# A change to a kernel

A Trainium2 kernel in Tile for eight cores. Each change is traced through the code before it is run; then its result is given, and at the end why.

## The inputs

From the reference program:

~~~python
kernel_name = 'mk_seq_preln_d1_jaxref_r4_aba6a8'
~~~

The reference program's inputs, by name, type and shape, before any split over the cores:

~~~text
L0_attn_x: bfloat16 [8, 1024, 256]
L0_attn_gamma: bfloat16 [256]
L0_attn_Wq: bfloat16 [256, 1024]
L0_attn_Wkv: bfloat16 [256, 2048]
L0_attn_W_bilinear: bfloat16 [16, 64, 64]
L0_attn_Wo: bfloat16 [1024, 256]
L0_ffn_ln1_g: bfloat16 [256]
L0_ffn_ln1_b: bfloat16 [256]
L0_ffn_w1: bfloat16 [1024, 256]
L0_ffn_b1: bfloat16 [1024]
L0_ffn_ln2_g: bfloat16 [1024]
L0_ffn_ln2_b: bfloat16 [1024]
L0_ffn_w2: bfloat16 [256, 1024]
L0_ffn_b2: bfloat16 [256]
~~~

## The kernel

This version passes the check below.

~~~python
import numpy as np
import concourse.bass as bass
import concourse.tile as tile
from concourse import mybir
FP32 = mybir.dt.float32
FP16 = mybir.dt.float16
BF16 = mybir.dt.bfloat16
ACT = mybir.ActivationFunctionType
ALU = mybir.AluOpType
AX = mybir.AxisListType
N = 1024
DIM = 256
NT = 8
NP = 8
EPS = 1e-5
def input_shard_spec():
    return {"L0_attn_x": (("core_a", "core_b", "hbm"), None, None)}
def _tables():
    d = 64
    theta = (1.0 / np.float32(10000.0) ** (np.arange(0, d, 2, dtype=np.float32) / np.float32(d))).astype(np.float32)
    fr = np.arange(N, dtype=np.float32)[:, None] * theta[None, :]
    emb = np.concatenate([fr, fr], axis=-1).astype(np.float32)
    c, s = np.cos(emb).T, np.sin(emb).T
    idx = np.arange(64)
    sgn = np.where(idx % 2 == 0, -1.0, 1.0)[:, None]
    cos2 = np.concatenate([c, c], 0)
    sin_signed = np.concatenate([s * sgn] * 2, 0)
    sin_partner = np.concatenate([s[idx ^ 1] * -sgn] * 2, 0)
    perm = (np.arange(128)[None, :] * 8 + np.arange(8)[:, None]).reshape(-1)
    tab = np.stack([cos2, sin_signed, sin_partner], 1)[:, :, perm].astype(np.float16)
    return tab
def kernel(tc, ins, outs):
    nc = tc.nc
    I = {k[3:]: v[tuple(slice(None) for _ in v.shape)] for k, v in ins.items()}
    out = outs[0]
    tab_np = _tables()
    tab_d = nc.inline_tensor(tab_np, name="rope_tab")
    eye_d = nc.inline_tensor(np.eye(128, dtype=np.float16), name="eye16")
    from contextlib import ExitStack
    with ExitStack() as st:
        cp = st.enter_context(tc.sbuf_pool(name="const", bufs=1))
        wp = st.enter_context(tc.sbuf_pool(name="work", bufs=2))
        dp = st.enter_context(tc.tile_pool(name="dram", bufs=1, space=bass.MemoryType.DRAM))
        psS = st.enter_context(tc.psum_pool(name="psS", bufs=3))
        psM = st.enter_context(tc.psum_pool(name="psM", bufs=2))
        held = [0]
        used = [0]
        def mtile(shape, dt=FP32):
            return psM.tile(shape, dt, name="m", tag="m")
        ET = mybir.EngineType
        st.enter_context(tc.manual_schedule(engines={ET.PE, ET.DVE, ET.Activation, ET.Pool, ET.SP}))
        x_sb = cp.tile([128, NT, DIM], BF16, name="x_sb")
        xv = I["attn_x"][0].rearrange("(p t) d -> p t d", p=128)
        wq = cp.tile([128, 2, 1024], BF16, name="wq")
        wkv = cp.tile([128, 2, 2048], BF16, name="wkv")
        wkv_v = I["attn_Wkv"].rearrange("(c p) n -> p c n", p=128)
        ident = cp.tile([128, 128], FP16, name="ident")
        identb = cp.tile([128, 128], BF16, name="identb")
        vecs = cp.tile([128, 6, 2], BF16, name="vecs")
        tab = cp.tile([128, 3, 1024], FP16, name="tab")
        bd = cp.tile([128, NP, 128], BF16, name="bd")
        bdp = cp.tile([128, NP, 128], BF16, name="bdp")
        wo = cp.tile([128, 8, DIM], BF16, name="wo")
        b1row = cp.tile([128, 1024], BF16, name="b1row")
        onerow = cp.tile([128, 512], BF16, name="onerow")
        hv = cp.tile([128, 3, 8], BF16, name="hv")
        b2bc = cp.tile([128, DIM], BF16, name="b2bc")
        wt = wp.tile([128, 2, 8, DIM], BF16, name="g", tag="g", bufs=1)
        wz = wp.tile([128, 2, 8, DIM], BF16, name="gq", tag="gq", bufs=1)
        w1t = wt[:, 0].rearrange("p a b -> p (a b)")
        w2t = wt[:, 1].rearrange("p a b -> p (a b)")
        neg = wz[:, 0].rearrange("p a b -> p (a b)")
        nc.sync.dma_start(out=x_sb[:, 0:4], in_=xv[:, 0:4])
        nc.scalar.dma_start(out=x_sb[:, 4:8], in_=xv[:, 4:8])
        nc.gpsimd.dma_start(out=ident[:], in_=eye_d[:, :])
        nc.vector.memset(bd[:], 0.0)
        nc.vector.memset(bdp[:], 0.0)
        nc.gpsimd.dma_start(out=vecs[:, 0, :], in_=I["attn_gamma"].rearrange("(c p) -> p c", p=128), allow_slow_non_contiguous=True)
        nc.sync.dma_start(out=wkv[:, :, 0:1024], in_=wkv_v[:, :, 0:1024])
        nc.scalar.dma_start(out=wq[:], in_=I["attn_Wq"].rearrange("(c p) n -> p c n", p=128))
        nc.sync.dma_start(out=tab[:], in_=tab_d[:, :, :])
        W = I["attn_W_bilinear"]
        for par in range(2):
            o = 64 * par
            wv_ = W[par::2].rearrange("q d e -> d q e")
            (nc.sync if par else nc.scalar).dma_start(out=bd[o:o + 64, :, o:o + 64], in_=wv_)
            (nc.sync if par else nc.scalar).dma_start(out=bdp[o:o + 64:2, :, o:o + 64], in_=wv_[1::2])
            (nc.sync if par else nc.scalar).dma_start(out=bdp[o + 1:o + 64:2, :, o:o + 64], in_=wv_[0::2])
        def late_loads():
            nc.sync.dma_start_transpose(out=w1t.rearrange("p (a b) -> p a b", a=2), in_=I["ffn_w1"])
            nc.sync.dma_start_transpose(out=wt[:, 1], in_=I["ffn_w2"])
        def late_loads2():
            nc.gpsimd.dma_start(out=wkv[:, :, 1024:2048], in_=wkv_v[:, :, 1024:2048])
            nc.gpsimd.dma_start(out=hv[:, 1, :], in_=I["ffn_ln2_g"].rearrange("(c p) -> p c", p=128), allow_slow_non_contiguous=True)
            nc.gpsimd.dma_start(out=hv[:, 2, :], in_=I["ffn_ln2_b"].rearrange("(c p) -> p c", p=128), allow_slow_non_contiguous=True)
            nc.gpsimd.dma_start(out=vecs[:, 1, :], in_=I["ffn_ln1_g"].rearrange("(c p) -> p c", p=128), allow_slow_non_contiguous=True)
            nc.gpsimd.dma_start(out=vecs[:, 2, :], in_=I["ffn_ln1_b"].rearrange("(c p) -> p c", p=128), allow_slow_non_contiguous=True)
            nc.gpsimd.memset(b1row[:], 0.0)
            nc.gpsimd.dma_start(out=b1row[0:1, :], in_=I["ffn_b1"].rearrange("(o n) -> o n", o=1))
            nc.gpsimd.dma_start(out=b2bc[:], in_=I["ffn_b2"].partition_broadcast(128))
            nc.gpsimd.dma_start(out=wo[:], in_=I["attn_Wo"].rearrange("(c p) n -> p c n", p=128))
        st6 = cp.tile([128, NT, 6], FP32, name="st6")
        mv = cp.tile([128, NT, 2], FP32, name="mv")
        rr = cp.tile([128, NT], FP32, name="rr")
        xnT = cp.tile([128, 2, N], FP16, name="xnT")
        xh = cp.tile([128, NT, DIM], FP16, name="xh")
        gam = cp.tile([128, 2], FP32, name="gam")
        nc.gpsimd.tensor_copy(out=identb[:], in_=ident[:])
        mhalf = cp.tile([128, NT], FP32, name="mhalf")
        nc.gpsimd.memset(mhalf[:], -0.5)
        nc.gpsimd.tensor_copy(out=gam[:], in_=vecs[:, 0, :])
        def double_rstd(r, var, n):
            nc.gpsimd.tensor_scalar(out=r, in0=var, scalar1=1.0 + EPS, scalar2=EPS * EPS, op0=ALU.mult, op1=ALU.add)
            nc.gpsimd.tensor_tensor(out=r, in0=r, in1=mhalf[:, 0:n], op=ALU.pow)
        for h in range(2):
            for t in range(4 * h, 4 * h + 4):
                nc.vector.bn_stats(out=st6[:, t, :], in_=x_sb[:, t, :])
                nc.vector.bn_aggr(out=mv[:, t, :], in_=st6[:, t, :])
            double_rstd(rr[:, 4 * h:4 * h + 4], mv[:, 4 * h:4 * h + 4, 1], 4)
        for h in range(2):
            for t in range(4 * h, 4 * h + 4):
                nc.vector.tensor_scalar(out=xh[:, t, :], in0=x_sb[:, t, :], scalar1=mv[:, t, 0:1],
                                        scalar2=rr[:, t:t + 1], op0=ALU.subtract, op1=ALU.mult)
            for c in range(2):
                pt = mtile([128, 512], FP16)
                for i in range(4):
                    t = 4 * h + i
                    nc.tensor.transpose(out=pt[:, i * 128:(i + 1) * 128], in_=xh[:, t, c * 128:(c + 1) * 128], identity=ident[:])
                if c == 0:
                    nc.vector.tensor_scalar(out=xnT[:, c, h * 512:(h + 1) * 512], in0=pt[:], scalar1=gam[:, c:c + 1], scalar2=None, op0=ALU.mult)
                else:
                    nc.scalar.activation(out=xnT[:, c, h * 512:(h + 1) * 512], in_=pt[:], func=ACT.Copy, scale=gam[:, c:c + 1])
        kt = cp.tile([128, NP, N], FP16, name="kt")
        va = cp.tile([128, NT, 16, 65], FP16, name="va")
        qzt = cp.tile([128, NP, 2, 512], FP16, name="qz")
        qz = [qzt[:, p] for p in range(NP)]
        nc.gpsimd.memset(qzt[64:128, :, 0, :], 0.0)
        nc.gpsimd.memset(qzt[0:64, :, 1, :], 0.0)
        nc.gpsimd.memset(va[:, :, :, 64:65], 1.0)
        def g_k(p):
            kraw = wp.tile([128, N], FP16, name="kraw")
            for j in range(2):
                while held[0] or used[0]:
                    yield
                ps = mtile([128, 512])
                used[0] = 1
                for c in range(2):
                    nc.tensor.matmul(ps[:], wkv[:, c, p * 128:(p + 1) * 128], xnT[:, c, j * 512:(j + 1) * 512], start=c == 0, stop=c == 1)
                nc.scalar.copy(out=kraw[:, j * 512:(j + 1) * 512], in_=ps[:])
                yield
            kc = wp.tile([128, N], FP16, name="kc")
            ks = wp.tile([128, N], FP16, name="ks")
            for j in range(2):
                s = slice(j * 512, (j + 1) * 512)
                e = nc.vector if p == 0 else nc.gpsimd
                e.tensor_tensor(out=kc[:, s], in0=kraw[:, s], in1=tab[:, 0, s], op=ALU.mult)
                e.tensor_tensor(out=ks[:, s], in0=kraw[:, s], in1=tab[:, 2, s], op=ALU.mult)
            yield
            yield
            yield
            for j in range(2):
                while held[0] or used[0]:
                    yield
                ps = mtile([128, 512])
                used[0] = 1
                nc.tensor.matmul(ps[:], bd[:, p, :], kc[:, j * 512:(j + 1) * 512], start=True, stop=False)
                nc.tensor.matmul(ps[:], bdp[:, p, :], ks[:, j * 512:(j + 1) * 512], start=False, stop=True)
                nc.scalar.mul(out=kt[:, p, j * 512:(j + 1) * 512], in_=ps[:], mul=0.125)
                yield
        def g_v(p):
            for tb in range(2):
                while held[0] or used[0]:
                    yield
                ps = mtile([128, 4, 128])
                used[0] = 1
                for i in range(4):
                    t = tb * 4 + i
                    for c in range(2):
                        nc.tensor.matmul(ps[:, i, :], xnT[:, c, t * 128:(t + 1) * 128],
                                         wkv[:, c, 1024 + p * 128:1024 + (p + 1) * 128], start=c == 0, stop=c == 1)
                nc.scalar.copy(out=va[:, tb * 4:(tb + 1) * 4, 2 * p:2 * p + 2, 0:64],
                               in_=ps[:].rearrange("p i (h d) -> p i h d", h=2))
                yield
        def g_q(p, half):
            o = half * 512
            while held[0] or used[0]:
                yield
            ps = mtile([128, 512])
            used[0] = 1
            for c in range(2):
                nc.tensor.matmul(ps[:], wq[:, c, p * 128:(p + 1) * 128], xnT[:, c, o:o + 512], start=c == 0, stop=c == 1)
            qraw = wp.tile([128, 512], FP16, name="qraw", bufs=3)
            nc.scalar.copy(out=qraw[:], in_=ps[:])
            yield
            qsw = wp.tile([128, 512], FP16, name="qsw", bufs=3)
            nc.sync.dma_start(out=qsw[0:128:2, :], in_=qraw[1:128:2, :])
            nc.sync.dma_start(out=qsw[1:128:2, :], in_=qraw[0:128:2, :])
            qa = wp.tile([128, 512], FP16, name="qa", bufs=3)
            eq = nc.vector if (p, half) == (0, 0) else nc.gpsimd
            eq.tensor_tensor(out=qa[:], in0=qraw[:], in1=tab[:, 0, o:o + 512], op=ALU.mult)
            yield
            yield
            yield
            yield
            yield
            qb = wp.tile([128, 512], FP16, name="qb")
            eq.tensor_tensor(out=qb[:], in0=qsw[:], in1=tab[:, 1, o:o + 512], op=ALU.mult)
            yield
            yield
            yield
            yield
            for par in range(2):
                s = slice(64 * par, 64 * par + 64)
                nc.vector.tensor_tensor(out=qz[p][s, par, :], in0=qa[s, :], in1=qb[s, :], op=ALU.add)
            yield
        w1q = cp.tile([128, 2, 1024], BF16, name="w1q")
        gp = cp.tile([128, 8, 256], FP16, name="gp")
        g1s = cp.tile([128, 2, 2], FP32, name="g1s")
        dbc = cp.tile([128, DIM], FP32, name="dbc")
        sc = cp.tile([128, 8], FP32, name="sc")
        ones_bf = cp.tile([128, 1], BF16, name="ones_bf")
        ones16c = cp.tile([128, 1], FP16, name="ones16c")
        onesf = wp.tile([128, 256], FP32, name="onesf", tag="x1")
        ones16 = cp.tile([128, 128], FP16, name="ones16")
        ab = cp.tile([128, 2], FP32, name="ab")
        mn = cp.tile([128, 2], FP32, name="mn")
        g2f = cp.tile([128, 8, 1], FP32, name="g2f")
        def g_prep():
            nc.gpsimd.memset(ones_bf[:], 1.0 / 1024)
            nc.gpsimd.memset(ones16c[:], 1.0 / 1024)
            nc.gpsimd.memset(onesf[:], 1.0)
            nc.gpsimd.memset(ones16[:], 1.0 / 1024)
            nc.gpsimd.memset(onerow[:], 1.0)
            nc.gpsimd.tensor_copy(out=g2f[:, :, 0], in_=hv[:, 1, :])
            bb = wp.tile([128, 8, 128], BF16, name="bb", tag="aT")
            nc.gpsimd.tensor_copy(out=bb[:], in_=hv[:, 2, :].unsqueeze(2).to_broadcast([128, 8, 128]))
            while held[0] or used[0]:
                yield
            pm = mtile([128, 2])
            used[0] = 1
            held[0] = 1
            nc.tensor.matmul(pm[:], onesf[:, 0:128], ab[:], start=True, stop=True)
            yield
            nc.vector.tensor_scalar(out=mn[:], in0=pm[:], scalar1=1.0 / (1024 * 256), scalar2=EPS, op0=ALU.mult, op1=ALU.max)
            held[0] = 0
            nc.vector.reciprocal(out=sc[:, 0:2], in_=mn[:])
            nc.vector.reciprocal(out=sc[:, 2:4], in_=sc[:, 0:2])
            yield
            nc.gpsimd.tensor_scalar(out=sc[:, 4:5], in0=sc[:, 1:2], scalar1=sc[:, 1:2], scalar2=-1.0, op0=ALU.mult, op1=ALU.mult)
            nc.gpsimd.tensor_scalar(out=sc[:, 5:6], in0=sc[:, 4:5], scalar1=-EPS, scalar2=None, op0=ALU.mult)
            nc.gpsimd.tensor_scalar(out=g1s[:, 0, :], in0=vecs[:, 1, :], scalar1=sc[:, 2:3], scalar2=None, op0=ALU.mult)
            nc.gpsimd.tensor_scalar(out=g1s[:, 1, :], in0=vecs[:, 2, :], scalar1=sc[:, 2:3], scalar2=None, op0=ALU.mult)
            for src, dst, k in ((w2t, wz[:, 1].rearrange("p a b -> p (a b)"), 1),
                                (w1t, w1q[:].rearrange("p a b -> p (a b)"), 0)):
                nc.vector.tensor_scalar(out=neg, in0=src, scalar1=sc[:, k:k + 1], scalar2=-0.5, op0=ALU.mult, op1=ALU.is_lt)
                yield
                nc.vector.tensor_scalar(out=dst, in0=src, scalar1=sc[:, k:k + 1], scalar2=0.5, op0=ALU.mult, op1=ALU.is_gt)
                yield
                nc.vector.tensor_tensor(out=dst, in0=dst, in1=neg, op=ALU.subtract)
                yield
            w2q = wz[:, 1]
            g2 = xh
            for c in range(8):
                nc.vector.tensor_scalar(out=g2[:, c, :], in0=w2q[:, c, :], scalar1=g2f[:, c, :], scalar2=None, op0=ALU.mult)
                if c % 4 == 3:
                    yield
            yield
            while held[0] or used[0]:
                yield
            pc = mtile([128, DIM])
            used[0] = 1
            held[0] = 1
            for c in range(8):
                nc.tensor.matmul(pc[:], ones16[:], g2[:, c, :], start=c == 0, stop=c == 7)
            yield
            csum = wp.tile([128, DIM], FP16, name="csum", tag="qraw", bufs=3)
            nc.vector.tensor_copy(out=csum[:], in_=pc[:])
            held[0] = 0
            yield
            for c in range(8):
                nc.vector.tensor_tensor(out=gp[:, c, 0:DIM], in0=g2[:, c, :], in1=csum[:], op=ALU.subtract)
                if c % 2 == 1:
                    yield
            while held[0] or used[0]:
                yield
            pd = mtile([128, DIM])
            used[0] = 1
            held[0] = 1
            for c in range(8):
                nc.tensor.matmul(pd[:], bb[:, c, :], w2q[:, c, :], start=c == 0, stop=c == 7)
            yield
            nc.vector.scalar_tensor_tensor(out=dbc[:], in0=pd[:], scalar=sc[:, 3:4], in1=b2bc[:], op0=ALU.mult, op1=ALU.add)
            held[0] = 0
            yield
        SENDS = ((0, 4), (4, 6), (6, 7), (7, 8))
        every = [dp.tile([8, 128, t1 - t0, DIM], BF16, name=f"every{t0}") for t0, t1 in SENDS]
        obuf = cp.tile([128, NT, DIM], BF16, name="obuf")
        x1d = {}
        posted = set()
        out_ready = set()
        normed = set()
        def g_post(t, attn, hslot, hTt):
            aT = wp.tile([128, 8, 128], FP16, name="aT", tag="aT")
            nc.sync.dma_start_transpose(out=aT[:], in_=attn)
            yield
            yield
            yield
            yield
            while held[0] or used[0]:
                yield
            py = mtile([128, DIM])
            held[0] = 1
            used[0] = 1
            for c in range(8):
                nc.tensor.matmul(py[:], aT[:, c, :], wo[:, c, :], start=c == 0, stop=False)
            nc.tensor.matmul(py[:], identb[:], x_sb[:, t, :], start=False, stop=True)
            yield
            x1 = wp.tile([128, DIM], FP32, name="x1")
            nc.scalar.copy(out=x1[:], in_=py[:])
            held[0] = 0
            yield
            s6 = wp.tile([128, 6], FP32, name="s6")
            m2 = wp.tile([128, 2], FP32, name="m2")
            r2 = wp.tile([128, 2], FP32, name="r2")
            nc.vector.bn_stats(out=s6[:], in_=x1[:])
            nc.vector.bn_aggr(out=m2[:], in_=s6[:])
            double_rstd(r2[:, 0:1], m2[:, 1:2], 1)
            nc.gpsimd.tensor_scalar(out=r2[:, 1:2], in0=m2[:, 0:1], scalar1=r2[:, 0:1], scalar2=-1.0, op0=ALU.mult, op1=ALU.mult)
            yield
            xd = wp.tile([128, DIM], FP32, name="xd", bufs=5)
            nc.gpsimd.tensor_tensor(out=xd[:], in0=x1[:], in1=dbc[:], op=ALU.add)
            x1d[t] = xd
            yield
            xh1 = wp.tile([128, DIM], FP16, name="xh1")
            nc.scalar.activation(out=xh1[:], in_=x1[:], func=ACT.Identity, scale=r2[:, 0:1], bias=r2[:, 1:2])
            yield
            while held[0] or used[0]:
                yield
            pt = mtile([128, 2, 128], FP16)
            used[0] = 1
            for c in range(2):
                nc.tensor.transpose(out=pt[:, c, :], in_=xh1[:, c * 128:(c + 1) * 128], identity=ident[:])
            for c in range(2):
                o = hTt[:, c, hslot * 128:(hslot + 1) * 128]
                nc.scalar.activation(out=o, in_=pt[:, c, :], func=ACT.Identity,
                                     scale=g1s[:, 0, c:c + 1], bias=g1s[:, 1, c:c + 1])
            posted.add(t)
            yield
        def up(S, hTs, hcs, n):
            for i, hc in enumerate(hcs):
                o = S[:, i * n:(i + 1) * n]
                for c in range(2):
                    nc.tensor.matmul(o, w1q[:, c, hc * 128:(hc + 1) * 128], hTs[:, c], start=c == 0, stop=False)
                nc.tensor.matmul(o, b1row[:, hc * 128:(hc + 1) * 128], onerow[:, 0:n], start=False, stop=True)
        bursts = []
        def g_ffn(tiles, hTt):
            n = 128 * len(tiles)
            while not posted.issuperset(tiles):
                yield
            g = wp.tile([128, 8, 512], FP16, name="g", tag="g", bufs=1)
            gq = wp.tile([128, 8, 512], BF16, name="gq", tag="gq", bufs=1)
            def burst():
                k = 1024 // n
                for h in range(0, 8, k):
                    S = psS.tile([128, N], FP32, name="S", tag="S")
                    up(S, hTt[:, :, 0:n], range(h, h + k), n)
                    nc.scalar.activation(out=g[:, h:h + k, 0:n], in_=S[:].rearrange("p (k n) -> p k n", k=k), func=ACT.Gelu)
                    for hc in range(h, h + k):
                        nc.gpsimd.tensor_tensor(out=gq[:, hc, 0:n], in0=g[:, hc, 0:n], in1=g[:, hc, 0:n], op=ALU.mult)
            bursts.append(burst)
            for _ in range(3 + len(tiles)):
                yield
            for i, t in enumerate(tiles):
                s = slice(i * 128, (i + 1) * 128)
                while held[0] or used[0]:
                    yield
                pq = mtile([128, 2])
                held[0] = 1
                used[0] = 1
                for hc in range(8):
                    nc.tensor.matmul(pq[:, 0:1], g[:, hc, s], ones16c[:], start=hc == 0, stop=hc == 7)
                for hc in range(8):
                    nc.tensor.matmul(pq[:, 1:2], gq[:, hc, s], ones_bf[:], start=hc == 0, stop=hc == 7)
                yield
                q = wp.tile([128, 4], FP32, name="q4")
                nc.scalar.copy(out=q[:, 0:2], in_=pq[:])
                held[0] = 0
                nc.gpsimd.tensor_tensor(out=q[:, 2:3], in0=q[:, 0:1], in1=q[:, 0:1], op=ALU.mult)
                nc.gpsimd.tensor_tensor(out=q[:, 2:3], in0=q[:, 2:3], in1=q[:, 1:2], op=ALU.subtract)
                nc.gpsimd.tensor_scalar(out=q[:, 1:2], in0=q[:, 2:3], scalar1=sc[:, 4:5], scalar2=sc[:, 5:6], op0=ALU.mult, op1=ALU.add)
                nc.gpsimd.tensor_tensor(out=q[:, 3:4], in0=q[:, 1:2], in1=mhalf[:, 0:1], op=ALU.pow)
                while held[0] or used[0]:
                    yield
                po = mtile([128, 256])
                held[0] = 1
                used[0] = 1
                for hc in range(8):
                    nc.tensor.matmul(po[:], g[:, hc, s], gp[:, hc, :], start=hc == 0, stop=hc == 7)
                yield
                nc.vector.scalar_tensor_tensor(out=obuf[:, t, :], in0=po[:], scalar=q[:, 3:4], in1=x1d[t][:], op0=ALU.mult, op1=ALU.add)
                held[0] = 0
                out_ready.add(t)
                yield
        attA = cp.tile([128, 4, 1024], FP16, name="attA")
        attn = {t: cp.tile([128, 1024], FP16, name=f"attn{t}") for t in range(4, 6)}
        for t in range(4):
            attn[t] = attA[:, t]
        attn[6], attn[7] = attA[:, 0], attA[:, 1]
        hA = cp.tile([128, 2, 512], FP16, name="hA")
        hB = cp.tile([128, 2, 512], FP16, name="hB")
        units = [(p, t) for p in range(NP) for t in range(4)] + [(p, t) for t in range(4, 8) for p in range(NP)]
        LAG = 5
        starts = {}
        deadline = {}
        def at(slot, gen, due=None):
            starts.setdefault(slot, []).append(gen)
            deadline[gen] = slot if due is None else due
        gk = {p: g_k(p) for p in range(NP)}
        gq_ = {(p, h): g_q(p, h) for p in range(NP) for h in range(2)}
        gv = {p: g_v(p) for p in range(NP)}
        for p in range(NP):
            b = 8 * p
            at(max(b - 18, 0), gk[p], b - 4)
            at(max(b - 20, 0), gq_[p, 0], b - 6)
            at(max(b - 6, 0), gv[p], b + 6)
            at(36 + 4 * p, gq_[p, 1], 40 + 4 * p)
        at(10, g_prep(), 0)
        for i in range(4):
            at(2 * LAG + 4 * ((28 + i) // 2 + 1) + 1 + 2 * (i % 2), g_post(i, attn[i][:] if i >= 4 else attn[i], i, hA))
        at(86, g_ffn([0, 1, 2, 3], hA))
        for i in range(4, 6):
            at(2 * LAG + 4 * (4 * i + 4) + 1, g_post(i, attn[i][:], i - 4, hB))
        Pt, PTs, Ss, Os = {}, {}, {}, {}
        def finish(g):
            if g in active:
                active.remove(g)
            used[0] = 0
            for _ in g:
                used[0] = 0
        def qk(s):
            p, t = units[s // 2]
            if s % 2 == 0:
                finish(gk[p])
                finish(gq_[p, t // 4])
            par, tl = s % 2, t % 4
            S = psS.tile([128, N], FP32, name="S", tag="S")
            Ss[s] = S
            for j in range(2):
                nc.tensor.matmul(S[:, j * 512:(j + 1) * 512], qz[p][:, par, tl * 128:(tl + 1) * 128],
                                 kt[:, p, j * 512:(j + 1) * 512], start=True, stop=True)
        nms = {}
        def soft_max(s):
            nm = nms[s] = wp.tile([128, 1], FP32, name="nm", bufs=6)
            nc.vector.tensor_reduce(out=nm[:], in_=Ss[s][:], axis=AX.X, op=ALU.max, negate=True)
        def soft_exp(s):
            u, par = s // 2, s % 2
            if par == 0:
                Pt[u] = wp.tile([128, 2, N], FP16, name="P", tag="P", bufs=3)
            P, S = Pt[u], Ss.pop(s)
            nc.scalar.activation(out=P[:, par, :], in_=S[:], func=ACT.Exp, bias=nms.pop(s)[:, 0:1])
            if u == 63:
                if par == 0:
                    PTs[u] = wp.tile([128, 16, 128], FP16, name="PT", tag="PT", bufs=6)
                nc.sync.dma_start_transpose(out=PTs[u][:, 8 * par:8 * par + 8, :], in_=P[:, par, :])
            elif par == 1:
                PTs[u] = wp.tile([128, 16, 128], FP16, name="PT", tag="PT", bufs=6)
                nc.sync.dma_start_transpose(out=PTs[u][:], in_=P[:].rearrange("p a n -> p (a n)"))
        def pv(s):
            u, par = s // 2, s % 2
            p, t = units[u]
            if par == 0 and u % 2 == 0:
                Os[u // 2] = mtile([128, 2, 2, 65])
            PT, O = PTs[u], Os[u // 2]
            for c in range(8):
                nc.tensor.matmul(O[:, u % 2, par, :], PT[:, par * 8 + c, :], va[:, c, 2 * p + par, :], start=c == 0, stop=c == 7)
            if par == 1:
                PTs.pop(u)
        rcs = {}
        def norm_r(w):
            rcs[w] = wp.tile([128, 2, 2, 1], FP32, name="rc", bufs=3)
            nc.vector.reciprocal(out=rcs[w][:], in_=Os[w][:, :, :, 64:65])
        def norm_m(w):
            O = Os.pop(w)
            rc = rcs.pop(w)
            (p, t), (p2, t2) = units[2 * w], units[2 * w + 1]
            if t == t2:
                nc.vector.tensor_tensor(out=attn[t][:, p * 128:(p + 2) * 128].rearrange("p (a h d) -> p a h d", a=2, h=2),
                                        in0=O[:, :, :, 0:64], in1=rc[:].to_broadcast([128, 2, 2, 64]), op=ALU.mult)
            else:
                nc.vector.tensor_tensor(out=attA[:, t:t + 2, p * 128:(p + 1) * 128].rearrange("p a (h d) -> p a h d", h=2),
                                        in0=O[:, :, :, 0:64], in1=rc[:].to_broadcast([128, 2, 2, 64]), op=ALU.mult)
            for v in (2 * w, 2 * w + 1):
                normed.add(units[v])
        active = []
        k0, q0 = gk[0], gq_[0, 0]
        def step(g):
            used[0] = 0
            next(g)
        step(q0)
        step(k0)
        step(k0)
        step(k0)
        step(q0)
        late_loads()
        late_loads2()
        step(k0)
        step(k0)
        step(k0)
        step(k0)
        junk = wz[:, 1].rearrange("p a b -> p (a b)")
        for _ in range(5):
            step(q0)
        for k in range(2):
            nc.scalar.activation(out=junk, in_=wt[:, k].rearrange("p a b -> p (a b)"), func=ACT.Abs, accum_out=ab[:, k:k + 1])
        finish(q0)
        finish(k0)
        qk(0)
        qk(1)
        for g, n in ((gq_[1, 0], 1), (gk[1], 3), (gq_[1, 0], 1)):
            for _ in range(n):
                step(g)
        active.extend((gq_[1, 0], gk[1]))
        def slot(s):
            used[0] = 0
            w = (s - 2 * LAG) // 4 - 1
            due = (s - 2 * LAG) % 4 == 0 and w >= 0
            soft_max(s)
            if due:
                norm_r(w)
            active.extend(g for g in starts.pop(s, []) if g not in active)
            for g in sorted(active, key=lambda g: deadline.get(g, 0)):
                try:
                    next(g)
                except StopIteration:
                    active.remove(g)
            if due:
                norm_m(w)
            soft_exp(s)
            while bursts:
                bursts.pop(0)()
            if s + 2 < 128:
                qk(s + 2)
            if 0 <= s - 2 * LAG < 128:
                pv(s - 2 * LAG)
        ov = out.rearrange("b (p t) d -> b p t d", p=128)
        is0 = nc.sync.partition_id() == 0
        groups = [list(range(8))]
        def send(cc, sem, k):
            t0, t1 = SENDS[k]
            e = every[k]
            inc = cc.remote_dma_broadcast_einops(e[:].rearrange("r p t d -> r p (t d)"), obuf[:, t0:t1, :].rearrange("p t d -> p (t d)"),
                                                 remote_sem=sem, repeat="R p f -> S R p f")
            cc.wait_inc(sem, inc, acquire=[e[:]])
        def store(k, r=slice(0, 8)):
            t0, t1 = SENDS[k]
            nc.sync.dma_start(out=ov[r, :, t0:t1, :], in_=every[k][r], cond=is0)
        storesA = list(range(8))
        def g_storeA():
            while storesA:
                r = storesA.pop()
                store(0, slice(r, r + 1))
                yield
                yield
        ffn45 = g_ffn([4, 5], hB)
        for s in range(128):
            if s >= 112 and ffn45 is not None and posted.issuperset((4, 5)):
                with tc.collective(replica_groups=groups, shared_outs=[every[0][:]], sems=1) as cc:
                    send(cc, cc.sems[0], 0)
                active.append(ffn45)
                ffn45 = None
                gst = g_storeA()
                at(s + 4, gst)
            slot(s)
        assert ffn45 is None and not starts
        active.remove(gst)
        for g in list(active):
            finish(g)
        for r in storesA:
            store(0, slice(r, r + 1))
        def post_ln(t, py):
            x1 = wp.tile([128, DIM], FP32, name="x1")
            nc.vector.tensor_tensor(out=x1[:], in0=py, in1=x_sb[:, t, :], op=ALU.add)
            s6 = wp.tile([128, 6], FP32, name="s6")
            m2 = wp.tile([128, 2], FP32, name="m2")
            r2 = wp.tile([128, 1], FP32, name="r2")
            nc.vector.bn_stats(out=s6[:], in_=x1[:])
            nc.vector.bn_aggr(out=m2[:], in_=s6[:])
            double_rstd(r2[:], m2[:, 1:2], 1)
            return x1, m2, r2
        def post_xh(t, x1, m2, r2):
            xh1 = wp.tile([128, DIM], FP16, name="xh1")
            nc.vector.tensor_scalar(out=xh1[:], in0=x1[:], scalar1=m2[:, 0:1], scalar2=r2[:], op0=ALU.subtract, op1=ALU.mult)
            pt = mtile([128, 2, 128], FP16)
            for c in range(2):
                nc.tensor.transpose(out=pt[:, c, :], in_=xh1[:, c * 128:(c + 1) * 128], identity=ident[:])
            o = hB[:, :, (t - 4) * 128:(t - 3) * 128]
            nc.vector.tensor_scalar(out=o[:, 0], in0=pt[:, 0, :], scalar1=g1s[:, 0, 0:1], scalar2=g1s[:, 1, 0:1], op0=ALU.mult, op1=ALU.add)
            nc.scalar.activation(out=o[:, 1], in_=pt[:, 1, :], func=ACT.Identity, scale=g1s[:, 0, 1:2], bias=g1s[:, 1, 1:2])
        def post_xd(t, x1):
            xd = wp.tile([128, DIM], FP32, name="xd", bufs=5)
            nc.vector.tensor_tensor(out=xd[:], in0=x1[:], in1=dbc[:], op=ALU.add)
            x1d[t] = xd
        gt = wp.tile([128, 8, 512], FP16, name="g", tag="g", bufs=1)
        gqt = wp.tile([128, 8, 512], BF16, name="gq", tag="gq", bufs=1)
        def ffn_up(t):
            i = t - 6
            gs = slice(i * 128, (i + 1) * 128)
            S = psS.tile([128, N], FP32, name="S", tag="S")
            up(S, hB[:, :, (t - 4) * 128:(t - 3) * 128], range(8), 128)
            for h in range(2):
                nc.scalar.activation(out=gt[:, 4 * h:4 * h + 4, gs], in_=S[:, 512 * h:512 * h + 512].rearrange("p (k n) -> p k n", k=4), func=ACT.Gelu)
            for h in range(2):
                nc.vector.tensor_tensor(out=gqt[:, 4 * h:4 * h + 4, gs], in0=gt[:, 4 * h:4 * h + 4, gs], in1=gt[:, 4 * h:4 * h + 4, gs], op=ALU.mult)
        def ffn_down(t):
            i = t - 6
            gs = slice(i * 128, (i + 1) * 128)
            W = psS.tile([128, N], FP32, name="S", tag="S")
            pq, po = W[:, 0:2], W[:, 512:768]
            for hc in range(8):
                nc.tensor.matmul(pq[:, 0:1], gt[:, hc, gs], ones16c[:], start=hc == 0, stop=hc == 7)
            for hc in range(8):
                nc.tensor.matmul(pq[:, 1:2], gqt[:, hc, gs], ones_bf[:], start=hc == 0, stop=hc == 7)
            for hc in range(8):
                nc.tensor.matmul(po, gt[:, hc, gs], gp[:, hc, :], start=hc == 0, stop=hc == 7)
            return pq, po
        def ffn_scale(pq):
            q = wp.tile([128, 4], FP32, name="q4")
            nc.vector.tensor_copy(out=q[:, 0:2], in_=pq)
            nc.vector.scalar_tensor_tensor(out=q[:, 2:3], in0=q[:, 0:1], scalar=q[:, 0:1], in1=q[:, 1:2], op0=ALU.mult, op1=ALU.subtract)
            nc.vector.tensor_scalar(out=q[:, 1:2], in0=q[:, 2:3], scalar1=sc[:, 4:5], scalar2=sc[:, 5:6], op0=ALU.mult, op1=ALU.add)
            nc.gpsimd.tensor_tensor(out=q[:, 3:4], in0=q[:, 1:2], in1=mhalf[:, 0:1], op=ALU.pow)
            return q
        def ffn_out(t, po, q):
            nc.vector.scalar_tensor_tensor(out=obuf[:, t, :], in0=po, scalar=q[:, 3:4], in1=x1d[t][:], op0=ALU.mult, op1=ALU.add)
        aT6 = wp.tile([128, 8, 128], FP16, name="aT", tag="aT")
        nc.scalar.activation(out=sc[:, 6:7], in_=sc[:, 0:1], func=ACT.Gelu)
        def norm(w):
            norm_r(w)
            norm_m(w)
        for v in range(128 - 2 * LAG, 126):
            w = (v // 2) // 2
            if v % 4 == 0 and v > 128 - 2 * LAG and w - 1 in Os:
                norm(w - 1)
            pv(v)
            if v == 121:
                pt6 = psS.tile([128, N], FP32, name="S", tag="S")[:, 0:512].bitcast(FP16).rearrange("p (c n) -> p c n", c=8)
                for c in range(8):
                    nc.tensor.transpose(out=pt6[:, c, :], in_=attn[6][:, c * 128:(c + 1) * 128], identity=ident[:])
                nc.scalar.copy(out=aT6[:], in_=pt6)
            if v == 123:
                py6 = psS.tile([128, N], FP32, name="S", tag="S")[:, 0:DIM]
                for c in range(8):
                    nc.tensor.matmul(py6, aT6[:, c, :], wo[:, c, :], start=c == 0, stop=c == 7)
                ln6 = post_ln(6, py6)
        aT7 = wp.tile([128, 8, 128], FP16, name="aT", tag="aT")
        pt7 = mtile([128, 8, 128], FP16)
        for c in range(6):
            nc.tensor.transpose(out=pt7[:, c, :], in_=attn[7][:, c * 128:(c + 1) * 128], identity=ident[:])
        nc.scalar.copy(out=aT7[:, 0:6, :], in_=pt7[:, 0:6, :])
        pv(126)
        pv(127)
        norm(31)
        py7 = psS.tile([128, N], FP32, name="S", tag="S")[:, 0:DIM]
        for c in range(6):
            nc.tensor.matmul(py7, aT7[:, c, :], wo[:, c, :], start=c == 0, stop=False)
        pt8 = mtile([128, 2, 128], FP16)
        for c in range(2):
            nc.tensor.transpose(out=pt8[:, c, :], in_=attn[7][:, 768 + c * 128:896 + c * 128], identity=ident[:])
        nc.vector.tensor_copy(out=aT7[:, 6:8, :], in_=pt8[:])
        post_xh(6, *ln6)
        for c in range(6, 8):
            nc.tensor.matmul(py7, aT7[:, c, :], wo[:, c, :], start=False, stop=c == 7)
        ln7 = post_ln(7, py7)
        ffn_up(6)
        post_xd(6, ln6[0])
        cc_ctx = tc.collective(replica_groups=groups, shared_outs=[e[:] for e in every[1:]], sems=3)
        with cc_ctx as cc:
            send(cc, cc.sems[0], 1)
            store(1)
            pq6, po6 = ffn_down(6)
            q6 = ffn_scale(pq6)
            post_xh(7, *ln7)
            post_xd(7, ln7[0])
            ffn_out(6, po6, q6)
            send(cc, cc.sems[1], 2)
            store(2)
            ffn_up(7)
            pq7, po7 = ffn_down(7)
            q7 = ffn_scale(pq7)
            ffn_out(7, po7, q7)
            send(cc, cc.sems[2], 3)
            store(3)
~~~

## The check

Each version is built for the chip and then run in the instruction-level simulator with its race detector on. The run must end, and the outputs must be finite and agree with the reference within bounds. A version can fail by a data race, a semaphore race, a deadlock, NaN or inf, wrong values, a read of memory that it has not written, or a refusal by the build. The simulator fills memory that was never written with NaN and refuses most reads of bytes that still belong to an earlier tile. Tile gives a tile its slot at its first write; tiles of one tag take their slots in the order in which the code first writes them, while other ready work may be reordered; a deadlock over slots is found when the kernel is built.

## Change 1, to the kernel above

~~~diff
--- before.py
+++ after.py
@@ -43,6 +43,13 @@
         dp = st.enter_context(tc.tile_pool(name="dram", bufs=1, space=bass.MemoryType.DRAM))
         psS = st.enter_context(tc.psum_pool(name="psS", bufs=3))
         psM = st.enter_context(tc.psum_pool(name="psM", bufs=2))
+        evacs = []
+        def late(f, *a, **k):
+            evacs.append(lambda: f(*a, **k))
+        def flush():
+            for f in evacs:
+                f()
+            evacs.clear()
         held = [0]
         used = [0]
         def mtile(shape, dt=FP32):
@@ -61,8 +68,7 @@
         bd = cp.tile([128, NP, 128], BF16, name="bd")
         bdp = cp.tile([128, NP, 128], BF16, name="bdp")
         wo = cp.tile([128, 8, DIM], BF16, name="wo")
-        b1row = cp.tile([128, 1024], BF16, name="b1row")
-        onerow = cp.tile([128, 512], BF16, name="onerow")
+        b1f = cp.tile([128, 8], FP32, name="b1f")
         hv = cp.tile([128, 3, 8], BF16, name="hv")
         b2bc = cp.tile([128, DIM], BF16, name="b2bc")
         wt = wp.tile([128, 2, 8, DIM], BF16, name="g", tag="g", bufs=1)
@@ -95,8 +101,7 @@
             nc.gpsimd.dma_start(out=hv[:, 2, :], in_=I["ffn_ln2_b"].rearrange("(c p) -> p c", p=128), allow_slow_non_contiguous=True)
             nc.gpsimd.dma_start(out=vecs[:, 1, :], in_=I["ffn_ln1_g"].rearrange("(c p) -> p c", p=128), allow_slow_non_contiguous=True)
             nc.gpsimd.dma_start(out=vecs[:, 2, :], in_=I["ffn_ln1_b"].rearrange("(c p) -> p c", p=128), allow_slow_non_contiguous=True)
-            nc.gpsimd.memset(b1row[:], 0.0)
-            nc.gpsimd.dma_start(out=b1row[0:1, :], in_=I["ffn_b1"].rearrange("(o n) -> o n", o=1))
+            nc.gpsimd.dma_start(out=hv[:, 0, :], in_=I["ffn_b1"].rearrange("(c p) -> p c", p=128), allow_slow_non_contiguous=True)
             nc.gpsimd.dma_start(out=b2bc[:], in_=I["ffn_b2"].partition_broadcast(128))
             nc.gpsimd.dma_start(out=wo[:], in_=I["attn_Wo"].rearrange("(c p) n -> p c n", p=128))
         st6 = cp.tile([128, NT, 6], FP32, name="st6")
@@ -132,10 +137,7 @@
                     nc.scalar.activation(out=xnT[:, c, h * 512:(h + 1) * 512], in_=pt[:], func=ACT.Copy, scale=gam[:, c:c + 1])
         kt = cp.tile([128, NP, N], FP16, name="kt")
         va = cp.tile([128, NT, 16, 65], FP16, name="va")
-        qzt = cp.tile([128, NP, 2, 512], FP16, name="qz")
-        qz = [qzt[:, p] for p in range(NP)]
-        nc.gpsimd.memset(qzt[64:128, :, 0, :], 0.0)
-        nc.gpsimd.memset(qzt[0:64, :, 1, :], 0.0)
+        qt = cp.tile([128, NP, 512], FP16, name="qt")
         nc.gpsimd.memset(va[:, :, :, 64:65], 1.0)
         def g_k(p):
             kraw = wp.tile([128, N], FP16, name="kraw")
@@ -146,7 +148,7 @@
                 used[0] = 1
                 for c in range(2):
                     nc.tensor.matmul(ps[:], wkv[:, c, p * 128:(p + 1) * 128], xnT[:, c, j * 512:(j + 1) * 512], start=c == 0, stop=c == 1)
-                nc.scalar.copy(out=kraw[:, j * 512:(j + 1) * 512], in_=ps[:])
+                late(nc.scalar.copy, out=kraw[:, j * 512:(j + 1) * 512], in_=ps[:])
                 yield
             kc = wp.tile([128, N], FP16, name="kc")
             ks = wp.tile([128, N], FP16, name="ks")
@@ -165,7 +167,10 @@
                 used[0] = 1
                 nc.tensor.matmul(ps[:], bd[:, p, :], kc[:, j * 512:(j + 1) * 512], start=True, stop=False)
                 nc.tensor.matmul(ps[:], bdp[:, p, :], ks[:, j * 512:(j + 1) * 512], start=False, stop=True)
-                nc.scalar.mul(out=kt[:, p, j * 512:(j + 1) * 512], in_=ps[:], mul=0.125)
+                if j == 0 and p > 0:
+                    late(nc.scalar.mul, out=kt[:, p, j * 512:(j + 1) * 512], in_=ps[:], mul=0.125)
+                else:
+                    late(nc.vector.tensor_scalar, out=kt[:, p, j * 512:(j + 1) * 512], in0=ps[:], scalar1=0.125, scalar2=None, op0=ALU.mult)
                 yield
         def g_v(p):
             for tb in range(2):
@@ -178,8 +183,8 @@
                     for c in range(2):
                         nc.tensor.matmul(ps[:, i, :], xnT[:, c, t * 128:(t + 1) * 128],
                                          wkv[:, c, 1024 + p * 128:1024 + (p + 1) * 128], start=c == 0, stop=c == 1)
-                nc.scalar.copy(out=va[:, tb * 4:(tb + 1) * 4, 2 * p:2 * p + 2, 0:64],
-                               in_=ps[:].rearrange("p i (h d) -> p i h d", h=2))
+                late(nc.scalar.copy, out=va[:, tb * 4:(tb + 1) * 4, 2 * p:2 * p + 2, 0:64],
+                     in_=ps[:].rearrange("p i (h d) -> p i h d", h=2))
                 yield
         def g_q(p, half):
             o = half * 512
@@ -190,7 +195,7 @@
             for c in range(2):
                 nc.tensor.matmul(ps[:], wq[:, c, p * 128:(p + 1) * 128], xnT[:, c, o:o + 512], start=c == 0, stop=c == 1)
             qraw = wp.tile([128, 512], FP16, name="qraw", bufs=3)
-            nc.scalar.copy(out=qraw[:], in_=ps[:])
+            late(nc.scalar.copy, out=qraw[:], in_=ps[:])
             yield
             qsw = wp.tile([128, 512], FP16, name="qsw", bufs=3)
             nc.sync.dma_start(out=qsw[0:128:2, :], in_=qraw[1:128:2, :])
@@ -209,9 +214,7 @@
             yield
             yield
             yield
-            for par in range(2):
-                s = slice(64 * par, 64 * par + 64)
-                nc.vector.tensor_tensor(out=qz[p][s, par, :], in0=qa[s, :], in1=qb[s, :], op=ALU.add)
+            eq.tensor_tensor(out=qt[:, p, :], in0=qa[:], in1=qb[:], op=ALU.add)
             yield
         w1q = cp.tile([128, 2, 1024], BF16, name="w1q")
         gp = cp.tile([128, 8, 256], FP16, name="gp")
@@ -230,7 +233,7 @@
             nc.gpsimd.memset(ones16c[:], 1.0 / 1024)
             nc.gpsimd.memset(onesf[:], 1.0)
             nc.gpsimd.memset(ones16[:], 1.0 / 1024)
-            nc.gpsimd.memset(onerow[:], 1.0)
+            nc.gpsimd.tensor_copy(out=b1f[:], in_=hv[:, 0, :])
             nc.gpsimd.tensor_copy(out=g2f[:, :, 0], in_=hv[:, 1, :])
             bb = wp.tile([128, 8, 128], BF16, name="bb", tag="aT")
             nc.gpsimd.tensor_copy(out=bb[:], in_=hv[:, 2, :].unsqueeze(2).to_broadcast([128, 8, 128]))
@@ -316,7 +319,7 @@
             nc.tensor.matmul(py[:], identb[:], x_sb[:, t, :], start=False, stop=True)
             yield
             x1 = wp.tile([128, DIM], FP32, name="x1")
-            nc.scalar.copy(out=x1[:], in_=py[:])
+            late(nc.scalar.copy, out=x1[:], in_=py[:])
             held[0] = 0
             yield
             s6 = wp.tile([128, 6], FP32, name="s6")
@@ -332,7 +335,7 @@
             x1d[t] = xd
             yield
             xh1 = wp.tile([128, DIM], FP16, name="xh1")
-            nc.scalar.activation(out=xh1[:], in_=x1[:], func=ACT.Identity, scale=r2[:, 0:1], bias=r2[:, 1:2])
+            late(nc.scalar.activation, out=xh1[:], in_=x1[:], func=ACT.Identity, scale=r2[:, 0:1], bias=r2[:, 1:2])
             yield
             while held[0] or used[0]:
                 yield
@@ -342,16 +345,13 @@
                 nc.tensor.transpose(out=pt[:, c, :], in_=xh1[:, c * 128:(c + 1) * 128], identity=ident[:])
             for c in range(2):
                 o = hTt[:, c, hslot * 128:(hslot + 1) * 128]
-                nc.scalar.activation(out=o, in_=pt[:, c, :], func=ACT.Identity,
-                                     scale=g1s[:, 0, c:c + 1], bias=g1s[:, 1, c:c + 1])
+                late(nc.scalar.activation, out=o, in_=pt[:, c, :], func=ACT.Identity,
+                     scale=g1s[:, 0, c:c + 1], bias=g1s[:, 1, c:c + 1])
             posted.add(t)
             yield
-        def up(S, hTs, hcs, n):
-            for i, hc in enumerate(hcs):
-                o = S[:, i * n:(i + 1) * n]
-                for c in range(2):
-                    nc.tensor.matmul(o, w1q[:, c, hc * 128:(hc + 1) * 128], hTs[:, c], start=c == 0, stop=False)
-                nc.tensor.matmul(o, b1row[:, hc * 128:(hc + 1) * 128], onerow[:, 0:n], start=False, stop=True)
+        def up1(o, hTs, hc):
+            for c in range(2):
+                nc.tensor.matmul(o, w1q[:, c, hc * 128:(hc + 1) * 128], hTs[:, c], start=c == 0, stop=c == 1)
         bursts = []
         def g_ffn(tiles, hTt):
             n = 128 * len(tiles)
@@ -360,13 +360,12 @@
             g = wp.tile([128, 8, 512], FP16, name="g", tag="g", bufs=1)
             gq = wp.tile([128, 8, 512], BF16, name="gq", tag="gq", bufs=1)
             def burst():
-                k = 1024 // n
-                for h in range(0, 8, k):
-                    S = psS.tile([128, N], FP32, name="S", tag="S")
-                    up(S, hTt[:, :, 0:n], range(h, h + k), n)
-                    nc.scalar.activation(out=g[:, h:h + k, 0:n], in_=S[:].rearrange("p (k n) -> p k n", k=k), func=ACT.Gelu)
-                    for hc in range(h, h + k):
-                        nc.gpsimd.tensor_tensor(out=gq[:, hc, 0:n], in0=g[:, hc, 0:n], in1=g[:, hc, 0:n], op=ALU.mult)
+                S = psS.tile([128, N], FP32, name="S", tag="S")
+                for hc in range(8):
+                    o = S[:, (hc % 2) * 512:(hc % 2) * 512 + n]
+                    up1(o, hTt[:, :, 0:n], hc)
+                    nc.scalar.activation(out=g[:, hc, 0:n], in_=o, func=ACT.Gelu, bias=b1f[:, hc:hc + 1])
+                    nc.gpsimd.tensor_tensor(out=gq[:, hc, 0:n], in0=g[:, hc, 0:n], in1=g[:, hc, 0:n], op=ALU.mult)
             bursts.append(burst)
             for _ in range(3 + len(tiles)):
                 yield
@@ -435,19 +434,23 @@
             if g in active:
                 active.remove(g)
             used[0] = 0
+            flush()
             for _ in g:
+                flush()
                 used[0] = 0
+            flush()
         def qk(s):
             p, t = units[s // 2]
             if s % 2 == 0:
                 finish(gk[p])
                 finish(gq_[p, t // 4])
             par, tl = s % 2, t % 4
+            r = slice(64 * par, 64 * par + 64)
             S = psS.tile([128, N], FP32, name="S", tag="S")
             Ss[s] = S
             for j in range(2):
-                nc.tensor.matmul(S[:, j * 512:(j + 1) * 512], qz[p][:, par, tl * 128:(tl + 1) * 128],
-                                 kt[:, p, j * 512:(j + 1) * 512], start=True, stop=True)
+                nc.tensor.matmul(S[:, j * 512:(j + 1) * 512], qt[r, p, tl * 128:(tl + 1) * 128],
+                                 kt[r, p, j * 512:(j + 1) * 512], start=True, stop=True)
         nms = {}
         def soft_max(s):
             nm = nms[s] = wp.tile([128, 1], FP32, name="nm", bufs=6)
@@ -496,6 +499,7 @@
         def step(g):
             used[0] = 0
             next(g)
+            flush()
         step(q0)
         step(k0)
         step(k0)
@@ -527,21 +531,21 @@
             soft_max(s)
             if due:
                 norm_r(w)
+                norm_m(w)
+            if s + 2 < 128:
+                qk(s + 2)
+            if 0 <= s - 2 * LAG < 128:
+                pv(s - 2 * LAG)
             active.extend(g for g in starts.pop(s, []) if g not in active)
             for g in sorted(active, key=lambda g: deadline.get(g, 0)):
                 try:
                     next(g)
                 except StopIteration:
                     active.remove(g)
-            if due:
-                norm_m(w)
             soft_exp(s)
+            flush()
             while bursts:
                 bursts.pop(0)()
-            if s + 2 < 128:
-                qk(s + 2)
-            if 0 <= s - 2 * LAG < 128:
-                pv(s - 2 * LAG)
         ov = out.rearrange("b (p t) d -> b p t d", p=128)
         is0 = nc.sync.partition_id() == 0
         groups = [list(range(8))]
@@ -606,9 +610,10 @@
             i = t - 6
             gs = slice(i * 128, (i + 1) * 128)
             S = psS.tile([128, N], FP32, name="S", tag="S")
-            up(S, hB[:, :, (t - 4) * 128:(t - 3) * 128], range(8), 128)
-            for h in range(2):
-                nc.scalar.activation(out=gt[:, 4 * h:4 * h + 4, gs], in_=S[:, 512 * h:512 * h + 512].rearrange("p (k n) -> p k n", k=4), func=ACT.Gelu)
+            for hc in range(8):
+                o = S[:, (hc % 2) * 512 + (hc // 2) * 128:(hc % 2) * 512 + (hc // 2 + 1) * 128]
+                up1(o, hB[:, :, (t - 4) * 128:(t - 3) * 128], hc)
+                nc.scalar.activation(out=gt[:, hc, gs], in_=o, func=ACT.Gelu, bias=b1f[:, hc:hc + 1])
             for h in range(2):
                 nc.vector.tensor_tensor(out=gqt[:, 4 * h:4 * h + 4, gs], in0=gt[:, 4 * h:4 * h + 4, gs], in1=gt[:, 4 * h:4 * h + 4, gs], op=ALU.mult)
         def ffn_down(t):
~~~

### Trace

1. Hunks in order.
 - A queue `evacs` with `late` and `flush` is added.
 - `b1row` and `onerow` give way to `b1f` [128,8] FP32, loaded through `hv[:, 0, :]`.
 - `qzt` and its two memsets give way to `qt` [128,NP,512].
 - The evacuations in `g_k`, `g_v`, `g_q` and `g_post` become `late` calls, and some `kt` scalings move to VectorE.
 - The rope add becomes one full-height add on `eq`.
 - `up` becomes `up1`, without the bias matmul. `burst` uses one S tile with alternating halves, and `ffn_up` interleaves halves; Gelu takes a bias.
 - `finish` and `step` flush.
 - `qk` contracts over 64 partitions.
 - `slot` now runs `norm_m`, `qk`, `pv`, then generators, `soft_exp`, `flush`, bursts.

2. Does any generator read an evacuated buffer before its `late` call is issued? In `g_q`, `late(nc.scalar.copy, out=qraw[:]...)` is followed by `yield`, and the DMA reading `qraw` comes on the next resume. `g_k` yields after each `late` on `kraw`, before `kc`. In `g_post`, x1 and xh1 are each followed by a `yield`. Between resumes stands `flush()`: at slot end, in `step`, or inside `for _ in g: flush()`. Arguments are bound when `late` is called, so the loop variable `o` is safe.

3. `posted.add(t)` now precedes the issue of the hA writes. Tile 3's `pt` step falls at slot 88, and `g_ffn` sees `posted` later in that slot and appends its burst. The slot end runs `flush()` and only then `bursts.pop(0)()`, so hA is written before `up1` reads it.

4. Does a moved `qk` call `finish` while `held[0]` is 1? Then `while held[0] or used[0]: yield` would spin for ever, since `finish` resets only `used`. `finish` is reached at even s. `g_prep` holds pm from slot 10 to 11, pc from 21 to 22, and pd from 27 to 28. So slot 22 runs `qk(24)`, unit 12, p=3, with `held` still 1; before the change the generators released it first. Thus gk[3] must be past its last `mtile` by slot 21.
 By hand, the PSUM grants are: slots 0 and 1 gv0; 2 and 3 gk1; 4 gq2; 5 and 6 gk2; 7 and 8 gv1; 9 gq3; 10 pm; 11 and 12 gk2; 13 and 14 gk3; 15 and 16 gv2; 17 gq4; 18 and 19 gk3. gk[3] takes its last tile at 19, and gq[3,0] took its only one at 9. The loop does not spin.
 Slot 28 runs `qk(30)`, still p=3, both generators finished.

5. Later holds come from `g_post` and `g_ffn`, first at slot 75. At slot 76 `qk(78)` finishes gq[7,1], which started at 64 when nothing was held and has its PSUM tile already. The last `gk` is needed at slot 54. Closed.

6. `pv` now precedes the generators, so `va` has one slot less. `pv(0)` at slot 10 needs gv0, flushed by slot 1. `pv(8)`, the first of p=1, comes at 18, and gv1 is done at 8. `pv(16)` comes at 26, gv2 done at 16. For later p the start is 8p-6 and the need 8p+10, with two grants wanted. Closed with margin.

7. psM, two slots. When due, `norm_m(w)` is the last read of the old O and now precedes the new O's first `pv`. After that come at most O and one `ps`, or O and one held tile. A `ps` without hold is evacuated by the same slot's flush, before the next slot allocates. Tiles made in `finish` are flushed at each resume. At most two are live.

8. psS, three slots of two banks. At slot s, S(s) and S(s+1) are live and `qk(s+2)` takes the third before `soft_exp(s)`. S(s-1) lost its last reader in slot s-1. The burst allocates after `soft_exp(s)`, and its Gelus are issued before the next `qk`. Six banks plus two make eight. The margin is zero but code order releases each slot in time.

9. Work tags with moved first writes. r2 (two slots): posts 0, 1 and 2 write it at slots 77, 79 and 81, and xh1(0) reads r2(0) at the flush of 79. xh1: written at flushes 79, 81 and 83; post 0's transposes wait out post 2's hold at 80 and run at 81, before xh1(2). x1: flushes 76, 78 and 80, with x1(0) last read at 79. aT: aT(2) at 75 is written after py(0), by deadline order. PT is lighter, since `pv(s-10)` now precedes the new PT. In the half-1 phase `qa` lives nine slots at a pitch of four: three tiles for `bufs=3`.

10. `qk` with `r = slice(64 * par, 64 * par + 64)`. Both operands start at partition 0 or 64, legal row positions. `bd` is block diagonal, so `kt` rows 64·par onward belong to head 2p+par; the dropped half met zeros before. Values match.
 The Trainium skill's TensorE page lets matmuls on distinct row groups overlap, and its PSUM page says two row tiles writing one bank collide. Do par 0 and par 1 ever share a bank unordered? Consecutive s write different S tiles. A slot is reused three steps later with the other parity, but after the max and Exp of the former tile, which waited for its matmuls; the new write waits for those readers.

11. `burst`: hc uses half hc%2, n=512 or 256. hc=2 rewrites the bank that hc=0's Gelu reads, an overlap Tile orders. For n=256, columns 256 to 511 of each half are neither written nor read.
 `ffn_up`: hc=2 starts a group in hc=0's bank at other columns. By the PSUM page a starting matmul clears the bits of the bank, not its data; hc=0's group is already closed, so its sums survive. PE against ACT on one bank is serialised by Tile.

12. Bias: `hv[:, 0, :]` is loaded by `late_loads2`, before slot 10 copies it to `b1f`; index 0 was unused. "(c p) -> p c" gives partition p, column hc the bias hc*128+p, matching the `up1` output rows. Gelu(S+b1) equals the former accumulated form. The bias is a [128,1] FP32 SBUF operand, legal on ScalarE.

13. Engine legality: the `kt` scaling on VectorE reads one PSUM operand and writes FP16 SBUF. The rope add on GpSimd touches SBUF only. `qt` is fully written by that add, and `finish(gq_...)` precedes each first read. Removed tiles leave no remaining name. SBUF use falls.

14. The tail: post 5 reaches `pt` at 116, so ffn45 joins at 117 with its burst there, and its last obuf write is at slot 127. `gst` joins at 121 and is still active when removed. The last due slot, 126, norms w=28; the tail resumes at norm(29).

15. No fault is found. The riskiest new access is the pair of `qk` row tiles with recycled S slots, closed by the max and Exp readers of each S. Next is the hold at slot 22, closed by gk[3] taking its last tile at slot 19. The forecast is a pass, with residual doubt over slot timing.

Verdict before the run: it passes the check (chance of passing: 83 in 100).

### Result

The version deadlocked.

~~~text
concourse.bass_interp.DeadlockException: Deadlock detected!
Tile qa_1477 (needed by I-1478, InstTensorTensor from kernel.py::205) is waiting for a slot of tag 'qa' (without tag= or offset=, a tile's tag is its name) of pool 'work' (bufs=3); all of that tag's slots are held by qa_1277, qa_1374, qa_1407.
Tile qsw_1607 (needed by I-1608, InstDMACopy from kernel.py::201) is waiting for a slot of tag 'qsw' (without tag= or offset=, a tile's tag is its name) of pool 'work' (bufs=3); all of that tag's slots are held by qsw_1371, qsw_1404, qsw_1474.
If the tiles on a line above must be live at the same time, raise bufs= for their tag or give some of them another tag.
Core 0, ins I-1509, InstTensorTensor from kernel.py::217 deadlocked waiting for instruction I-1478, InstTensorTensor from kernel.py::205 to start in instruction I-1509
Core 0, ins I-1511, InstTensorTensor from kernel.py::212 deadlocked waiting for instruction I-1509, InstTensorTensor from kernel.py::217 to start in instruction I-1511
Core 0, ins I-1538, InstTensorTensor from kernel.py::212 deadlocked waiting for instruction I-1511, InstTensorTensor from kernel.py::212 to start in instruction I-1538
Core 0, ins I-1591, InstTensorTensor from kernel.py::217 deadlocked waiting for instruction I-1538, InstTensorTensor from kernel.py::212 to complete in instruction I-1591
Core 0, ins I-1593, InstMatmult from kernel.py::452 deadlocked waiting for instruction I-1591, InstTensorTensor from kernel.py::217 to complete in instruction I-1593
Core 0, ins I-1594, InstMatmult from kernel.py::452 deadlocked waiting for instruction I-1591, InstTensorTensor from kernel.py::217 to complete in instruction I-1594
Core 0, ins I-1594, InstMatmult from kernel.py::452 deadlocked waiting for instruction I-1593, InstMatmult from kernel.py::452 to start in instruction I-1594
Core 0, ins I-1596, InstMatmult from kernel.py::478 deadlocked waiting for instruction I-1594, InstMatmult from kernel.py::452 to start in instruction I-1596
[cut]
~~~

## Trying a fix

The printed part of the message (its end is cut) says that `qa_1477` needs a fourth slot and I-1509, the rope add, stands behind its I-1478. The change moved that add from VectorE to `eq`, which is Pool here, as is the `qa` multiply. A `qa` lives from one slot after its PSUM grant to ten after. Recounted, the likely grants are gq[1,1] 40, gq[2,1] 44, gq[7,0] 45, gq[3,1] 48, so `qa` is written at 41, 45, 46 and 49, but the first is released at 50. Pool waits at 49 for its own later add; formerly VectorE could run it. Step 9 counted only the half-1 pitch and missed gq[7,0]. `qsw_1607` waits because I-1511, a `qb` multiply, follows I-1509. The repair can supply a fourth `qa` slot; this keeps the full-height add on Pool. By the same count `qsw` peaks at three and `qb` at two.

~~~diff
--- before.py
+++ after.py
@@ -201,5 +201,5 @@
             nc.sync.dma_start(out=qsw[0:128:2, :], in_=qraw[1:128:2, :])
             nc.sync.dma_start(out=qsw[1:128:2, :], in_=qraw[0:128:2, :])
-            qa = wp.tile([128, 512], FP16, name="qa", bufs=3)
+            qa = wp.tile([128, 512], FP16, name="qa", bufs=4)
             eq = nc.vector if (p, half) == (0, 0) else nc.gpsimd
             eq.tensor_tensor(out=qa[:], in0=qraw[:], in1=tab[:, 0, o:o + 512], op=ALU.mult)
~~~

Four slots let I-1478 start at slot 49, and the add at 50 releases the first `qa` before the next write at 54. The peak is four. The extra tile costs 1 KiB per partition, far less than the dropped `qz` half, `b1row` and `onerow`. `qsw` and `qb` meet their limits exactly and rest on deadline order. The remaining risk is a second fault hidden in the later post, burst or tail code. Chance of passing: 82 in 100.

The patched version passed the check.

The pass confirms that a fourth `qa` slot cures the deadlock, and nothing that it hid failed the check; the patched version was not run on a chip. The grant slots were counted by hand and no run printed them. The patch adds no order and takes back nothing of the change; it gives up 1 KiB per partition. Returning the add to `nc.vector` would be another place to mend, at the price of that part.

## Why change 1 failed

The rule, from the message and the code's order, is that an instruction waiting for a slot blocks those ordered behind it on its engine. Where `manual_schedule` fixes an engine's order, as here, no write may therefore need a slot that only a later instruction of the same queue frees.

Before the change the same `bufs=3` and the same yields were safe, because the add sat on VectorE and could free the slot while GpSimd waited.

On a chip. The build stops while the instructions are being ordered, so no program exists and nothing reaches a chip.

The trace in hindsight. Step 9 went wrong: "In the half-1 phase `qa` lives nine slots at a pitch of four: three tiles for `bufs=3`." The steady pitch does give three, but two start schedules overlap. `at(max(b - 20, 0), gq_[p, 0], b - 6)` starts gq_[7, 0] at slot 36, and `at(36 + 4 * p, gq_[p, 1], 40 + 4 * p)` starts the half-1 generators from 36 on. With deadline 50, gq_[7, 0] waits behind gk[6] and gv[5] and so lands among them. Step 4's hand count, carried on past slot 19, would have shown it.

Step 13 checked that the GpSimd add was a legal operand form. It did not ask whether that add frees a slot the same queue waits for. Both the schedule lines and the `eq` line were printed.

To carry over. When a change moves a tile's last reader onto the engine that writes that tag's tiles, list the writes and last reads in that engine's order and check that no write needs a slot freed by a later read. Count live tiles where two start schedules overlap, not only at the steady pitch.
